# A change to a kernel

A Trainium2 kernel in raw Bass. Each change is traced through the code before it is run; then its result is given, and at the end why.

## The reference

~~~python
import numpy as np
import jax
import jax.numpy as jnp
def _softmax(x, axis=-1):
    return jax.nn.softmax(x, axis=axis)
def _gelu(x):
    return jax.nn.gelu(x, approximate=True)
def _silu(x):
    return jax.nn.silu(x)
def _sigmoid(x):
    return jax.nn.sigmoid(x)
def _layernorm(x, axis=-1, eps=1e-05):
    m = jnp.mean(x, axis=axis, keepdims=True)
    v = jnp.var(x, axis=axis, keepdims=True)
    return (x - m) / jnp.sqrt(v + eps)
def _scatter_add(tgt, idx, src, axis=0):
    return tgt.at[idx].add(src)
def _segment_sum(src, seg, n):
    return jax.ops.segment_sum(src, seg, n)
kernel_name = 'mk_adj_preln_d1_adj_r2_e39c36'
def setup_inputs(seed: int=0):
    np.random.seed(seed)
    _w = jnp.asarray
    def _rec_inputs():
        import jax
        import jax.numpy as jnp
        _gk = jax.random.key(seed)
        x = -0.0005207 + 1.001 * jax.random.normal(jax.random.fold_in(_gk, 1), (4096, 128), jnp.float32)
        _w = (1.0 + jnp.arange(4096, dtype=jnp.float32)) ** (-0.5)
        _w = _w / _w.mean()
        _pij = jnp.clip(0.00390625 * _w[:, None] * _w[None, :], 0.0, 1.0)
        _a = jax.random.uniform(jax.random.fold_in(_gk, 2), (4096, 4096)) < _pij
        adj = _a.astype(jnp.int32)
        return (x, adj)
    x, adj = _rec_inputs()
    def _L0_gnn_setup():
        import jax, jax.numpy as jnp
        import numpy as np
        ALPHA = 0.2
        NEG_INF = -9000000000000000.0
        key = jax.random.key(seed)
        k1, k2, k3, k4 = jax.random.split(key, 4)
        N, F_in, F_out = (4096, 128, 128)
        x = jax.random.normal(k1, (N, F_in), dtype=jnp.float32)
        adj = jax.random.randint(k2, (N, N), 0, 2, dtype=jnp.int32)
        W = jax.random.normal(k3, (F_in, F_out), dtype=jnp.float32) * (1.0 / np.sqrt(F_in))
        a = jax.random.normal(k4, (2 * F_out, 1), dtype=jnp.float32) * 0.05
        return {'x': x, 'adj': adj, 'W': W, 'a': a}
    _L0_gnn_all = _L0_gnn_setup()
    _L0_gnn_in = {k: v for k, v in _L0_gnn_all.items() if k in ('W', 'a')}
    del _L0_gnn_all
    return {'x': x, 'adj': adj, 'L0_gnn_W': _L0_gnn_in['W'], 'L0_gnn_a': _L0_gnn_in['a']}
def reference(x, adj, L0_gnn_W, L0_gnn_a):
    import jax
    import jax.numpy as jnp
    def _L0_gnn_ref(x, adj, W, a):
        import jax, jax.numpy as jnp
        import numpy as np
        ALPHA = 0.2
        NEG_INF = -9000000000000000.0
        h = x @ W
        F_out = h.shape[1]
        a1 = a[:F_out, 0]
        a2 = a[F_out:, 0]
        s1 = h @ a1
        s2 = h @ a2
        e = jax.nn.leaky_relu(s1[:, None] + s2[None, :], negative_slope=ALPHA)
        scores = jnp.where(adj > 0, e, NEG_INF)
        attention = jax.nn.softmax(scores, axis=1)
        h_prime = attention @ h
        return jax.nn.elu(h_prime)
    h = jnp.maximum(_layernorm(x, axis=-1), 0.0)
    x = x + _L0_gnn_ref(h, adj, L0_gnn_W, L0_gnn_a)
    return x
_drawn_inputs = setup_inputs
def setup_inputs(seed=0):
    import zlib
    import numpy as np
    out = dict(_drawn_inputs(seed))
    spreads = {}
    factors = {}
    for name, (base, spread) in spreads.items():
        noise = np.random.default_rng([zlib.crc32(name.encode()), seed]).standard_normal(out[name].shape)
        drawn = base * np.exp(spread * noise) if base else spread * noise
        out[name] = jnp.asarray(drawn.astype(out[name].dtype))
    for name, factor in factors.items():
        out[name] = (out[name] * factor).astype(out[name].dtype)
    return out
~~~

## The kernel

This version passes the check below. Lines that stand in the diff are not repeated here, as marked.

~~~python
import concourse.bass as bass
from concourse import mybir
from contextlib import ExitStack
def gat_kernel(nc: bass.Bass, x: bass.AP, adj: bass.AP, adjT: bass.AP, W: bass.AP, wT: bass.AP, a: bass.AP,
               out: bass.AP):
    import math
    fp32 = mybir.dt.float32
    fp16 = mybir.dt.float16
    bf16 = mybir.dt.bfloat16
    i32 = mybir.dt.int32
    ALU = mybir.AluOpType
    ACT = mybir.ActivationFunctionType
    AX = mybir.AxisListType
    P = 128
    N, F = x.shape
    T = N // P
    GT = 4
    G = T // GT
    GC = GT * P
    CT = 8
    C = T // CT
    ST = 8
    S = T // ST
    SC = ST * P
    HB = ST // 2
    PB = 2
    Q = T // PB
    PC = PB * SC
    R = 8
    MR = 4
    WR = 8
    D = F + 1
    EPS = 1e-5
    SLOPE = 0.2
    NEG = -9000000000000000.0
    LIFT = 2.0 ** 96
# ... lines 37 to 42 stand in the diff
    x_v = x.rearrange("(p t) f -> p t f", p=P)
    out_v = out.rearrange("(p t) f -> p t f", p=P)
    adj_v = adj.rearrange("(p t) n -> t p n", p=P)
    ctx = ExitStack()
    with ctx:
        def sb(name, shape, dt=fp32):
            return ctx.enter_context(nc.sbuf_tensor(name, shape, dt))
        def sem(name):
            return ctx.enter_context(nc.semaphore(name))
        xs = sb("xs", [P, T, F])
        ww = sb("ww", [P, F + 2])
        wT_sb = sb("wT_sb", [P, F])
        a_sb = sb("a_sb", [P, 2])
        ident = sb("ident", [P, P])
        ones = sb("ones", [P, P])
        bst = sb("bst", [P, T, 6])
# ... lines 59 to 64 stand in the diff
        rest = sb("rest", [P, D])
        hsum_part = sb("hsum_part", [P, 3, D], bf16)
        hsum_rows = sb("hsum_rows", [96, D], bf16)
# ... lines 68 to 77 stand in the diff
        flag = sb("flag", [P, 1], i32)
        cqf = sb("cqf", [P, 2, T])
        cqp = sb("cqp", [P, 2, T])
        vf = sb("vf", [P, T])
        cp = sb("cp", [P, N])
        gf = sb("gf", [P, 2, GT, D])
        gs = sb("gs", [P, T, 2 * D], fp16)
        ring = sb("ring", [P, R, PC], i32)
        mask = sb("mask", [P, MR, PC], bf16)
        w = sb("w", [P, WR, SC])
        XN = 4
        xn = w[:, 0:2, :].rearrange("p b (g k f) -> p (b g) k f", g=2, k=GT)
        yT = w[:, 2, :].rearrange("p (g n) -> p g n", g=2)
        acc = sb("acc", [P, ST, D])
        rt = sb("rt", [P, ST])
        res = sb("res", [P, ST, F])
        en = sb("en", [P, ST, F])
        late = w[:, 7, :]
        row_adj = ring[:, 0:2, :].rearrange("p k n -> p (k n)")
        scores = w[:, 0:4, :].rearrange("p b n -> p (b n)")
        penalty = ring[:, 2:4, :].rearrange("p k n -> p (k n)").bitcast(fp32)
        scores_t = scores.rearrange("p (q t) -> p t q", t=T)
        s2_bc = cp[:, :]
        s2_bc_t = cp[:, :].rearrange("p (q t) -> p t q", t=T)
        probs_T = late[:, 0:GC]
        g_hp = late[:, GC:GC + F]
        g_en = late[:, GC + F:GC + 2 * F]
        g_res = late[:, GC + 2 * F:GC + 3 * F]
        g_cols = late[:, GC + 3 * F:GC + 3 * F + 4]
        neg_max, den = g_cols[:, 0:1], g_cols[:, 1:2]
        ps = ctx.enter_context(nc.psum_tensor("ps", [P, 8, 512], fp32))
        cqp16 = cqp[:, :, :].bitcast(fp16).rearrange("p c (n h) -> p c n h", h=2)
        w16 = [w[:, k, :].bitcast(fp16).rearrange("p (n h) -> p n h", h=2) for k in range(WR)]
        x_in = [sem(f"x_in{c}") for c in range(C)]
# ... lines 112 to 117 stand in the diff
        ww_ready = sem("ww_ready")
        norm_ready = sem("norm_ready")
        dve_step = sem("dve_step")
        act_step = sem("act_step")
        pool_step = sem("pool_step")
        var_ready = sem("var_ready")
        std_ready = sem("std_ready")
        rstd_ready = sem("rstd_ready")
        xn_pool = sem("xn_pool")
        xn_dve = sem("xn_dve")
        xT_ready = sem("xT_ready")
        yT_ready = sem("yT_ready")
        h_mm = sem("h_mm")
        h_ready = sem("h_ready")
        ysum_ready = sem("ysum_ready")
        hsum_mm = sem("hsum_mm")
        hsum_ready = sem("hsum_ready")
# ... lines 135 to 143 stand in the diff
        cq_hi = sem("cq_hi")
        cq_ready = sem("cq_ready")
        c_turned = sem("c_turned")
        c_act = sem("c_act")
        c_dve = sem("c_dve")
        gf_ready = sem("gf_ready")
        g_hi = sem("g_hi")
        g_ready = sem("g_ready")
        mask_ready = sem("mask_ready")
        w_ready = sem("w_ready")
        w_used = sem("w_used")
        acc_done = sem("acc_done")
        hi_copied = sem("hi_copied")
        acc_ready = sem("acc_ready")
        fin_step = sem("fin_step")
        min_ready = sem("min_ready")
        en_ready = sem("en_ready")
        res_ready = sem("res_ready")
        gen_col = sem("gen_col")
        gen_row = sem("gen_row")
        gen_s2 = sem("gen_s2")
        gen_adj = sem("gen_adj")
        gen_step = sem("gen_step")
        gen_scores = sem("gen_scores")
        gen_probs = sem("gen_probs")
        gen_turned = sem("gen_turned")
        gen_copied = sem("gen_copied")
        gen_num = sem("gen_num")
        gen_min = sem("gen_min")
        gen_exp = sem("gen_exp")
        gen_res = sem("gen_res")
        gen_out = sem("gen_out")
        block = ctx.enter_context(nc.Block())
        def chosen(eng):
            eng.wait_ge(flag_ready, 1)
            return eng.value_load(flag[0:1, 0:1], min_val=0, max_val=1)
        @block.sync
        def _(sp):
            for c in range(C):
                sp.dma_start(xs[:, c * CT:(c + 1) * CT, :], x_v[:, c * CT:(c + 1) * CT, :]).then_inc(x_in[c], 16)
            for k in range(R):
                sp.dma_start(ring[:, k, :], adjT[k]).then_inc(adj_in[k], 16)
            general = chosen(sp)
            with sp.If(general == 0):
                with sp.Fori(1, S * Q // R) as r:
# ... lines 189 to 194 stand in the diff
                sp.dma_start(row_adj, adj_v[0]).then_inc(gen_adj, 16)
                with sp.Fori(1, T) as t:
                    sp.wait_ge(gen_scores, t)
                    sp.dma_start(row_adj, adj_v[t]).then_inc(gen_adj, 16)
        @block.gpsimd
        def _(pool):
            nc.gpsimd.memset(ident[:, :], 0.0).then_inc(ident_zero, 1)
            pool.wait_ge(ident_zero, 1)
            nc.gpsimd.affine_select(out=ident[:, :], in_=ident[:, :], compare_op=ALU.not_equal, fill=1.0,
                                    base=0, pattern=[[-1, P]], channel_multiplier=1).then_inc(ident_ready, 1)
            nc.gpsimd.memset(ones[:, :], 1.0)
# ... lines 206 to 218 stand in the diff
                    pool.wait_ge(g_ready, u - 1)
                for k in range(GT):
                    t = u * GT + k
                    last = nc.gpsimd.tensor_scalar(gf[:, u % 2, k, :], hs[:, t, 0:D], vf[:, t:t + 1], GSCALE,
                                                   ALU.mult, ALU.mult)
                last.then_inc(gf_ready, 1)
                pool.wait_ge(g_hi, u + 1)
# ... lines 226 to 232 stand in the diff
                for u in range(1, G):
                    g_unit(u)
                pool.wait_ge(hsum_ready, 1)
                steps = [0]
                def step(ins):
                    steps[0] += 1
                    ins.then_inc(pool_step, 1)
                    pool.wait_ge(pool_step, steps[0])
                step(nc.gpsimd.tensor_copy(hsum_part[:, 0, :], hsum[:, :]))
                step(nc.gpsimd.tensor_tensor(rest[:, :], hsum[:, :], hsum_part[:, 0, :], ALU.subtract))
                step(nc.gpsimd.tensor_copy(hsum_part[:, 1, :], rest[:, :]))
                step(nc.gpsimd.tensor_tensor(rest[:, :], rest[:, :], hsum_part[:, 1, :], ALU.subtract))
                step(nc.gpsimd.tensor_copy(hsum_part[:, 2, :], rest[:, :]))
# ... lines 246 to 255 stand in the diff
                    pool.dma_start(out_v[:, bass.ds(t, 1), :], g_res.unsqueeze(1)).then_inc(gen_out, 16)
                pool.wait_ge(gen_out, 16 * T)
        @block.tensor
        def _(pe):
            def turn(g):
                pe.wait_ge(xn_pool, g + 1)
                pe.wait_ge(xn_dve, g + 1)
                if g >= 2:
                    pe.wait_ge(yT_ready, g - 1)
# ... lines 265 to 273 stand in the diff
                if g + 1 < G:
                    turn(g + 1)
                pe.wait_ge(yT_ready, g + 1)
                if g >= 2:
                    pe.wait_ge(h_ready, g - 1)
                for k in range(GT):
                    last = nc.tensor.matmul(ps[:, 2 + 2 * (g % 2) + k // 2, (k % 2) * 256:(k % 2) * 256 + F + 2],
                                            yT[:, g % 2, k * P:(k + 1) * P], ww[:, :], start=True, stop=True)
# ... lines 282 to 294 stand in the diff
                    last = nc.tensor.transpose(ps[:, g, k * P:(k + 1) * P], cqp[:, 0, t:t + 1].to_broadcast([P, P]),
                                               ident[:, :])
                last.then_inc(c_turned, 1)
            pe.wait_ge(ysum_ready, 1)
# ... lines 299 to 306 stand in the diff
                        pe.wait_ge(g_ready, jb // GT + 1)
                    if first and jb == T - 1:
                        pe.wait_ge(hrows_ready, 1)
                    pe.wait_ge(w_ready, s * T + (jb + 1))
                    for i in range(ST):
                        if jb == 0 and not first and i % HB == 0:
                            pe.wait_ge(acc_ready, (s - 1) * 2 + (i // HB + 1))
                        hi = w16[jb % WR][:, i * P:(i + 1) * P, 1]
                        lo = w16[jb % WR][:, i * P:(i + 1) * P, 0]
                        nc.tensor.matmul(ps[:, i, 0:2 * D], hi, gs[:, jb, :], start=(jb == 0), stop=False)
                        if jb == T - 1:
                            nc.tensor.matmul(ps[:, i, 0:D], tiny[:, :], hsum_rows[:, :], start=False, stop=False)
                        last = nc.tensor.matmul(ps[:, i, 0:D], lo, gs[:, jb, 0:D], start=False,
                                                stop=(jb == T - 1))
                        if jb == T - 1 and i % HB == HB - 1:
                            last.then_inc(acc_done, 1)
                    if jb < T - 1:
                        last.then_inc(w_used, 1)
            general = chosen(pe)
            with pe.If(general == 0):
                super_tile(0, True)
                with pe.Fori(1, S) as s:
                    super_tile(s, False)
            with pe.If(general == 1):
                with pe.Fori(0, T) as t:
                    pe.wait_ge(gen_col, t + 1)
                    nc.tensor.matmul(ps[:, 0, 0:P], square[:, :], ident[:, :], start=True, stop=True).then_inc(gen_row, 1)
                with pe.Fori(0, T) as t:
                    pe.wait_ge(gen_probs, t + 1)
                    for g in range(G):
                        for k in range(GT):
                            last = nc.tensor.transpose(ps[:, 0, k * P:(k + 1) * P], scores_t[:, g * GT + k, :],
                                                       ident[:, :])
                        last.then_inc(gen_turned, 1)
                        pe.wait_ge(gen_copied, t * G + (g + 1))
                        for k in range(GT):
                            j = g * GT + k
                            last = nc.tensor.matmul(ps[:, 1, 0:F], probs_T[:, k * P:(k + 1) * P], hs[:, j, 0:F],
                                                    start=(j == 0), stop=(j == T - 1))
                    last.then_inc(gen_num, 1)
        @block.scalar
        def _(act):
            act.dma_start(wT_sb[:, :], wT).then_inc(w_in, 16)
            act.dma_start(ww[:, 0:F], W).then_inc(w_in, 16)
            act.dma_start(a_sb[:, :], a).then_inc(w_in, 16)
            def deviations(c):
                act.wait_ge(var_ready, c + 1)
                nc.scalar.activation(std[:, c * CT:(c + 1) * CT], mv[:, c * CT:(c + 1) * CT, 1], ACT.Sqrt,
                                     bias=EPS).then_inc(std_ready, 1)
            def read_h(g):
# ... lines 357 to 365 stand in the diff
                if g >= 2:
                    act.wait_ge(h_mm, g - 1)
                nc.scalar.activation(yT[:, g % 2, :], ps[:, g % 2, :], ACT.Relu,
                                     accum_out=ysum[:, g:g + 1]).then_inc(yT_ready, 1)
# ... lines 370 to 379 stand in the diff
                                 scale=SLOPE - 1.0).then_inc(act_step, 1)
            act.wait_ge(act_step, 1)
            nc.scalar.mul(cqp16[:, :, :, 1], cqf[:, :, :], TRUNC).then_inc(cq_hi, 1)
            nc.scalar.activation(vf[:, :], sc[:, :, 1], ACT.Exp, bias=neg_m2[:, :]).then_inc(v_ready, 1)
# ... lines 384 to 417 stand in the diff
                pieces(0, True)
                with act.Fori(1, S) as s:
                    pieces(s, False)
                copy_high(S - 1)
                exponential(S - 1)
            with act.If(general == 1):
                with act.Fori(0, T) as t:
                    act.wait_ge(gen_scores, t + 1)
                    nc.scalar.activation(scores, scores, ACT.Exp, bias=neg_max, accum_out=den).then_inc(gen_probs, 1)
                    for g in range(G):
                        act.wait_ge(gen_turned, t * G + (g + 1))
                        nc.scalar.copy(probs_T, ps[:, 0, :]).then_inc(gen_copied, 1)
                    act.wait_ge(gen_min, t + 1)
                    nc.scalar.activation(g_en, g_en, ACT.Exp).then_inc(gen_exp, 1)
        @block.vector
        def _(dve):
            steps = [0]
            def step(ins):
# ... lines 436 to 501 stand in the diff
                    dve.wait_ge(mask_ready, s * Q + (q + 1))
                if jb >= WR:
                    dve.wait_ge(w_used, s * (T - 1) + (jb - WR + 1))
                elif not first and jb < WR - 1:
                    dve.wait_ge(w_used, (s - 1) * (T - 1) + (T - WR + jb + 1))
                elif not first:
                    dve.wait_ge(acc_done, s * 2)
                nc.vector.scalar_tensor_tensor(
                    w[:, jb % WR, :], cp[:, bass.ds(s * SC, SC)], cqp[:, 1, jb:jb + 1],
                    mask[:, q % MR, (jb % PB) * SC:(jb % PB + 1) * SC], ALU.max, ALU.min).then_inc(w_ready, 1)
# ... lines 512 to 540 stand in the diff
            general = chosen(dve)
            with dve.If(general == 0):
                blocks(0, True)
# ... lines 544 to 549 stand in the diff
                    nc.vector.tensor_copy(square[:, :], sc[:, bass.ds(t, 1), 1].to_broadcast([P, P])).then_inc(gen_col, 1)
                    dve.wait_ge(gen_row, t + 1)
                    nc.vector.tensor_copy(s2_bc_t[:, bass.ds(t, 1), :],
                                          ps[:, 0, 0:P].unsqueeze(1)).then_inc(gen_s2, 1)
                    dve.wait_ge(gen_s2, t + 1)
                STEPS = 7
                def row_tile(t, first):
                    done = [0]
                    def gstep(ins):
                        done[0] += 1
                        ins.then_inc(gen_step, 1)
                        dve.wait_ge(gen_step, t * STEPS + done[0])
                    dve.wait_ge(gen_adj, 16 * (t + 1))
                    nc.vector.tensor_scalar(penalty, row_adj, 0.0, NEG, ALU.is_le, ALU.mult)
                    gstep(nc.vector.tensor_scalar(scores, s2_bc, sc[:, bass.ds(t, 1), 0], None, ALU.add))
                    gstep(nc.vector.scalar_tensor_tensor(scores, scores, SLOPE, scores, ALU.mult, ALU.max))
                    gstep(nc.vector.tensor_tensor(scores, scores, penalty, ALU.add))
                    gstep(nc.vector.reduce_max(g_cols[:, 2:3], scores, AX.X))
                    nc.vector.tensor_scalar(neg_max, g_cols[:, 2:3], -1.0, None, ALU.mult).then_inc(gen_scores, 1)
                    dve.wait_ge(gen_probs, t + 1)
                    gstep(nc.vector.reciprocal(g_cols[:, 3:4], den))
                    dve.wait_ge(gen_num, t + 1)
                    if not first:
                        dve.wait_ge(gen_out, 16 * t)
                    gstep(nc.vector.tensor_scalar(g_hp, ps[:, 1, 0:F], g_cols[:, 3:4], None, ALU.mult))
                    nc.vector.tensor_scalar(g_en, g_hp, 0.0, None, ALU.min).then_inc(gen_min, 1)
                    dve.wait_ge(gen_exp, t + 1)
                    gstep(nc.vector.scalar_tensor_tensor(g_hp, g_hp, 0.0, g_en, ALU.max, ALU.add))
                    nc.vector.scalar_tensor_tensor(g_res.unsqueeze(1), g_hp.unsqueeze(1), -1.0,
                                                   xs[:, bass.ds(t, 1), :], ALU.add, ALU.add).then_inc(gen_res, 1)
                row_tile(0, True)
                with dve.Fori(1, T) as t:
                    row_tile(t, False)
    return nc
def kernel(x, adj, L0_gnn_W, L0_gnn_a):
    import numpy as _np
    import concourse.bacc as _bacc
    from concourse import mybir as _mybir
    from concourse.bass_utils import run_bass_kernel_spmd as _run
    nc = _bacc.Bacc("TRN2", target_bir_lowering=False, num_devices=1)
    x, adj, W, a = (_np.asarray(v) for v in (x, adj, L0_gnn_W, L0_gnn_a))
    blocks = adj.reshape(128, 4, 8, 128, 16, 2).transpose(1, 4, 3, 5, 2, 0).reshape(64, 128, 2048)
    arrays = {
        "x": _np.ascontiguousarray(x),
        "adj": _np.ascontiguousarray(adj),
        "adjT": _np.ascontiguousarray(blocks),
        "W": _np.ascontiguousarray(W),
        "wT": _np.ascontiguousarray(W.T),
        "a": _np.ascontiguousarray(a.reshape(2, 128).T),
    }
    args = [nc.dram_tensor(f"in_{n}", v.shape, _mybir.dt.from_np(v.dtype), kind="ExternalInput").ap()
            for n, v in arrays.items()]
    args.append(nc.dram_tensor("out", x.shape, _mybir.dt.float32, kind="ExternalOutput").ap())
    gat_kernel(nc, *args)
    r = _run(nc, [{f"in_{n}": v for n, v in arrays.items()}], core_ids=[0])
    return r.results[0]["out"]
~~~

## The check

Each version is built for the chip and then run in the instruction-level simulator with its race detector on. The run must end, and the outputs must be finite and agree with the reference within bounds. A version can fail by a data race, a semaphore race, a deadlock, NaN or inf, wrong values, a read of memory that it has not written, or a refusal by the build. The simulator fills memory that was never written with NaN and refuses most reads of bytes that still belong to an earlier tile. The race detector takes semaphore waits and drains, with what follows from them, as order. Queue order serves between TensorE's matmuls and transposes, except in the row-tile case below; on another engine it does not order a compute instruction's write after an earlier compute instruction's read, whatever the distance. It also counts as data races, when nothing orders them, two engines on one PSUM bank and 32-partition quadrant, reads included; two matmuls from different row tiles of one tiling mode into one bank and quadrant; and two Pool instructions in which different Q7 cores both read or both write the same 16 partitions, the cores being counted from each operand's start partition. A wait on an engine's compute instruction covers its earlier compute instructions. Most reads of SBUF or PSUM bytes last written under another tensor's name are refused, padding included.

## Change 1, to the kernel above

~~~diff
--- before.py
+++ after.py
@@ -37,6 +37,7 @@
     LOGTOP = 12 * math.log(2.0)
     GSCALE = 1024.0
     TRUNC = 1.0 - 2.0 ** -11
+    WARM = 24
     TINY = 2.0 ** -80
     WINDOW = -100.0
     NORM2_MAX, NORM2_MIN = 30.0, 2.0 ** -8
@@ -59,6 +60,7 @@
         mv = sb("mv", [P, T, 2])
         std = sb("std", [P, T])
         rstd = sb("rstd", [P, T])
+        shift = sb("shift", [P, T])
         ysum = sb("ysum", [P, G + 1])
         square = sb("square", [P, P])
         hsum = sb("hsum", [P, D])
@@ -68,10 +70,9 @@
         tiny = sb("tiny", [96, P], bf16)
         hs = sb("hs", [P, T, F + 2])
         sc = sb("sc", [P, T, 2])
-        st = sb("st", [P, 4])
-        m5 = sb("m5", [P, 1])
-        diag = sb("diag", [4, 4])
-        mx = sb("mx", [P, 4])
+        st = sb("st", [P, 3])
+        m5 = sb("m5", [P, 3])
+        mx = sb("mx", [P, 3])
         bias_cq = sb("bias_cq", [P, 1])
         neg_m2 = sb("neg_m2", [P, 1])
         viol = sb("viol", [P, 4])
@@ -112,6 +113,7 @@
         w_in = sem("w_in")
         adj_in = [sem(f"adj_in{k}") for k in range(R)]
         out_done = sem("out_done")
+        last_out = sem("last_out")
         ident_zero = sem("ident_zero")
         ident_ready = sem("ident_ready")
         wa_mm = sem("wa_mm")
@@ -135,9 +137,12 @@
         hrows_ready = sem("hrows_ready")
         st_ready = sem("st_ready")
         st_t = sem("st_t")
-        diag_ready = sem("diag_ready")
+        max_ready = sem("max_ready")
         mx_mm = sem("mx_mm")
         bias_ready = sem("bias_ready")
+        bn_step = sem("bn_step")
+        mx_read = sem("mx_read")
+        ones_col = sem("ones_col")
         flag_ready = sem("flag_ready")
         ones_ready = sem("ones_ready")
         v_ready = sem("v_ready")
@@ -189,6 +194,11 @@
                     for k in range(R):
                         sp.wait_ge(mask_ready, r * R + (k - R + 1))
                         sp.dma_start(ring[:, k, :], adjT[r * R + k]).then_inc(adj_in[k], 16)
+                for half in range(2):
+                    sp.wait_ge(res_ready, (S - 1) * 2 + half + 1)
+                    t = (S - 1) * ST + half * HB
+                    sp.dma_start(out_v[:, t:t + HB, :], res[:, half * HB:(half + 1) * HB, :]).then_inc(last_out, 16)
+                sp.wait_ge(last_out, 32)
             with sp.If(general == 1):
                 for k in range(R):
                     sp.wait_ge(adj_in[k], 16)
@@ -206,13 +216,13 @@
             nc.gpsimd.memset(tiny[:, :], TINY / 32)
             nc.gpsimd.memset(hsum[:, F:D], float(N)).then_inc(ones_ready, 1)
             for g in range(G):
-                pool.wait_ge(rstd_ready, g // 2 + 1)
+                pool.wait_ge(rstd_ready, 2 * (g // 2 + 1))
                 if g >= XN:
                     pool.wait_ge(xT_ready, g - XN + 1)
                 for k in range(GT - 1):
                     t = g * GT + k
-                    last = nc.gpsimd.tensor_scalar(xn[:, g % XN, k, :], xs[:, t, :], mv[:, t, 0:1],
-                                                   rstd[:, t:t + 1], ALU.subtract, ALU.mult)
+                    last = nc.gpsimd.tensor_scalar(xn[:, g % XN, k, :], xs[:, t, :], rstd[:, t:t + 1],
+                                                   shift[:, t:t + 1], ALU.mult, ALU.add)
                 last.then_inc(xn_pool, 1)
             def g_unit(u):
                 if u >= 2:
@@ -226,7 +236,7 @@
                 nc.gpsimd.tensor_tensor(gs[:, u * GT:(u + 1) * GT, D:2 * D], gf[:, u % 2, :, :],
                                         gs[:, u * GT:(u + 1) * GT, 0:D], ALU.subtract).then_inc(g_ready, 1)
             pool.wait_ge(v_ready, 1)
-            pool.wait_ge(cq_ready, 1)
+            pool.wait_ge(ones_col, 1)
             g_unit(0)
             general = chosen(pool)
             with pool.If(general == 0):
@@ -246,10 +256,10 @@
                 for k in range(3):
                     last = nc.gpsimd.tensor_copy(hsum_rows[32 * k:32 * k + 32, :], hsum_part[32 * k:32 * k + 32, k, :])
                 last.then_inc(hrows_ready, 1)
-                with pool.Fori(0, S) as s:
-                    pool.wait_ge(res_ready, s + 1)
+                with pool.Fori(0, S - 1) as s:
+                    pool.wait_ge(res_ready, s * 2 + 2)
                     pool.dma_start(out_v[:, bass.ds(s * ST, ST), :], res[:, :, :]).then_inc(out_done, 16)
-                pool.wait_ge(out_done, 16 * S)
+                pool.wait_ge(out_done, 16 * (S - 1))
             with pool.If(general == 1):
                 with pool.Fori(0, T) as t:
                     pool.wait_ge(gen_res, t + 1)
@@ -265,9 +275,11 @@
                 for k in range(GT):
                     last = nc.tensor.transpose(ps[:, g % 2, k * P:(k + 1) * P], xn[:, g % XN, k, :], ident[:, :])
                 last.then_inc(xT_ready, 1)
+            pe.wait_ge(ident_ready, 1)
+            for k in range(WARM):
+                nc.tensor.transpose(ps[:, 7, 0:P], ident[:, :], ident[:, :])
             pe.wait_ge(w_in, 48)
             nc.tensor.matmul(ps[:, 7, 0:2], wT_sb[:, :], a_sb[:, :], start=True, stop=True).then_inc(wa_mm, 1)
-            pe.wait_ge(ident_ready, 1)
             turn(0)
             pe.wait_ge(ww_ready, 1)
             for g in range(G):
@@ -282,13 +294,13 @@
                 last.then_inc(h_mm, 1)
             pe.wait_ge(st_ready, 1)
             pe.wait_ge(norm_ready, 1)
-            nc.tensor.transpose(ps[0:4, 0, 0:P], st[:, :], ident[:, :]).then_inc(st_t, 1)
-            pe.wait_ge(diag_ready, 1)
-            pe.wait_ge(ones_ready, 1)
-            nc.tensor.matmul(ps[:, 6, 0:4], ones[0:4, :], diag[:, :], start=True, stop=True).then_inc(mx_mm, 1)
+            nc.tensor.transpose(ps[0:3, 6, 0:P], st[:, :], ident[:, :]).then_inc(st_t, 1)
+            pe.wait_ge(max_ready, 1)
+            nc.tensor.matmul(ps[:, 7, 0:3], m5[0:3, 0:1].to_broadcast([3, P]), ident[0:3, 0:3], start=True,
+                             stop=True).then_inc(mx_mm, 1)
             pe.wait_ge(cq_ready, 1)
             pe.wait_ge(h_ready, G)
-            pe.wait_ge(bias_ready, 1)
+            pe.wait_ge(mx_read, 1)
             for g in range(G):
                 for k in range(GT):
                     t = g * GT + k
@@ -299,8 +311,8 @@
             pe.wait_ge(c_dve, 1)
             nc.tensor.matmul(ps[:, 0, 0:F], square[:, :], ww[:, 0:F], start=True, stop=True).then_inc(hsum_mm, 1)
             pe.wait_ge(hsum_ready, 1)
-            pe.wait_ge(c_dve, 2)
-            pe.wait_ge(c_act, 6)
+            pe.wait_ge(c_dve, 4)
+            pe.wait_ge(c_act, 4)
             def super_tile(s, first):
                 for jb in range(T):
                     if first and jb % GT == 0:
@@ -357,9 +369,15 @@
                 act.wait_ge(h_mm, g + 1)
                 v = ps[:, 2 + 2 * (g % 2):4 + 2 * (g % 2), :].rearrange("p b (k c) -> p (b k) c", k=2)
                 nc.scalar.copy(hs[:, g * GT:(g + 1) * GT, :], v[:, :, 0:F + 2]).then_inc(h_ready, 1)
+            def sanitise(s, q, first):
+                act.wait_ge(adj_in[q % R], 16 * (s * (Q // R) + (q // R + 1)))
+                if not (first and q < MR):
+                    act.wait_ge(w_ready, (s * Q + (q - MR + 1)) * PB)
+                nc.scalar.activation(mask[:, q % MR, :], ring[:, q % R, :], ACT.Relu,
+                                     scale=LIFT).then_inc(mask_ready, 1)
             deviations(0)
             act.wait_ge(w_in, 48)
-            nc.scalar.activation(square[:, :], wT_sb[:, :], ACT.Square, accum_out=st[:, 3:4]).then_inc(norm_ready, 1)
+            nc.scalar.activation(square[:, :], wT_sb[:, :], ACT.Square, accum_out=st[:, 2:3]).then_inc(norm_ready, 1)
             deviations(1)
             for g in range(G):
                 act.wait_ge(xT_ready, g + 1)
@@ -370,10 +388,11 @@
                 if g % 2 == 0 and g // 2 + 2 < C:
                     deviations(g // 2 + 2)
                 if g == 4:
-                    nc.scalar.activation(m5[0:1, :], std[0:1, 0:1], ACT.Exp, scale=0.0)
+                    nc.scalar.activation(rt[0:1, 0:1], std[0:1, 0:1], ACT.Exp, scale=0.0)
                 if g >= 1:
                     read_h(g - 1)
             read_h(G - 1)
+            sanitise(0, 0, True)
             act.wait_ge(bias_ready, 1)
             nc.scalar.activation(cqf[:, 0, :], sc[:, :, 0], ACT.Exp, bias=bias_cq[:, :], scale=1.0 - SLOPE)
             nc.scalar.activation(cqf[:, 1, :], sc[:, :, 1], ACT.Exp, bias=bias_cq[:, :],
@@ -384,34 +403,32 @@
             def g_high(u):
                 act.wait_ge(gf_ready, u + 1)
                 nc.scalar.copy(gs[:, u * GT:(u + 1) * GT, 0:D], gf[:, u % 2, :, :]).then_inc(g_hi, 1)
-            def sanitise(s, q, first):
-                act.wait_ge(adj_in[q % R], 16 * (s * (Q // R) + (q // R + 1)))
-                if not (first and q < MR):
-                    act.wait_ge(w_ready, (s * Q + (q - MR + 1)) * PB)
-                nc.scalar.activation(mask[:, q % MR, :], ring[:, q % R, :], ACT.Relu,
-                                     scale=LIFT).then_inc(mask_ready, 1)
-            for g in range(1, G):
+            for g in range(1, G, 2):
                 act.wait_ge(c_turned, g + 1)
-                if g < 7:
-                    nc.scalar.copy(cp[:, g * GC:(g + 1) * GC], ps[:, g, :]).then_inc(c_act, 1)
+                nc.scalar.copy(cp[:, g * GC:(g + 1) * GC], ps[:, g, :]).then_inc(c_act, 1)
                 if g == 1:
                     g_high(0)
+                if g == 5:
+                    sanitise(0, 1, True)
             def copy_high(s):
                 for half in range(2):
                     act.wait_ge(acc_done, s * 2 + (half + 1))
                     b = half * HB
                     nc.scalar.copy(acc[:, b:b + HB, :], ps[:, b:b + HB, 0:D]).then_inc(hi_copied, 1)
             def exponential(s):
-                act.wait_ge(min_ready, s + 1)
-                nc.scalar.activation(en[:, :, :], en[:, :, :], ACT.Exp).then_inc(en_ready, 1)
+                for half in range(2):
+                    b = half * HB
+                    act.wait_ge(min_ready, s * 2 + (half + 1))
+                    nc.scalar.activation(en[:, b:b + HB, :], en[:, b:b + HB, :], ACT.Exp).then_inc(en_ready, 1)
             def pieces(s, first):
                 for q in range(Q):
                     if first and q % 2 == 1 and q // 2 + 1 < G:
                         g_high(q // 2 + 1)
-                    sanitise(s, q, first)
+                    if not first or q >= 2:
+                        sanitise(s, q, first)
                     if q == 1 and not first:
                         copy_high(s - 1)
-                    if q == 4 and not first:
+                    if q == 3 and not first:
                         exponential(s - 1)
             general = chosen(act)
             with act.If(general == 0):
@@ -436,66 +453,72 @@
                 steps[0] += 1
                 ins.then_inc(dve_step, 1)
                 dve.wait_ge(dve_step, steps[0])
-            def stats(c):
+            def moments(c):
                 dve.wait_ge(x_in[c], 16)
                 for t in range(c * CT, (c + 1) * CT):
-                    last = nc.vector.bn_stats(bst[:, t, :], xs[:, t, :])
-                step(last)
+                    nc.vector.bn_stats(bst[:, t, :], xs[:, t, :]).then_inc(bn_step, 1)
+            def aggregate(c):
+                dve.wait_ge(bn_step, (c + 1) * CT)
                 for t in range(c * CT, (c + 1) * CT):
                     last = nc.vector.bn_aggr(mv[:, t, :], bst[:, t, :])
                 last.then_inc(var_ready, 1)
             def normalise(c):
+                cols = slice(c * CT, (c + 1) * CT)
                 dve.wait_ge(std_ready, c + 1)
-                nc.vector.reciprocal(rstd[:, c * CT:(c + 1) * CT], std[:, c * CT:(c + 1) * CT]).then_inc(rstd_ready, 1)
-                dve.wait_ge(rstd_ready, c + 1)
+                nc.vector.reciprocal(rstd[:, cols], std[:, cols]).then_inc(rstd_ready, 1)
+                dve.wait_ge(rstd_ready, 2 * c + 1)
+                nc.vector.scalar_tensor_tensor(shift[:, cols], mv[:, cols, 0], -1.0, rstd[:, cols], ALU.mult,
+                                               ALU.mult).then_inc(rstd_ready, 1)
                 for g in (2 * c, 2 * c + 1):
                     if g >= XN:
                         dve.wait_ge(xT_ready, g - XN + 1)
                     t = g * GT + GT - 1
                     nc.vector.tensor_scalar(xn[:, g % XN, GT - 1, :], xs[:, t, :], mv[:, t, 0:1],
                                             rstd[:, t:t + 1], ALU.subtract, ALU.mult).then_inc(xn_dve, 1)
-            stats(0)
-            stats(1)
-            normalise(0)
-            dve.wait_ge(wa_mm, 1)
-            nc.vector.tensor_copy(ww[:, F:F + 2], ps[:, 7, 0:2]).then_inc(ww_ready, 1)
-            stats(2)
-            normalise(1)
-            stats(3)
-            normalise(2)
-            normalise(3)
+            moments(0)
+            aggregate(0)
+            for c in range(1, C):
+                moments(c)
+                if c == 2:
+                    dve.wait_ge(wa_mm, 1)
+                    nc.vector.tensor_copy(ww[:, F:F + 2], ps[:, 7, 0:2]).then_inc(ww_ready, 1)
+                normalise(c - 1)
+                aggregate(c)
+            normalise(C - 1)
             dve.wait_ge(h_ready, G)
-            nc.vector.tensor_copy(sc[:, :, :], hs[:, :, F:F + 2])
-            nc.vector.reduce_max(st[:, 0:2], hs[:, :, F:F + 2].rearrange("p t c -> p c t"), AX.X)
-            step(nc.vector.tensor_reduce(m5[:, :], hs[:, :, F + 1], AX.X, ALU.min))
-            nc.vector.tensor_scalar(st[:, 2:3], m5[:, :], -1.0, None, ALU.mult).then_inc(st_ready, 1)
-            nc.vector.memset(hs[:, :, F:D], 1.0)
+            nc.vector.tensor_reduce(m5[:, 1:2], hs[:, :, F + 1], AX.X, ALU.min)
+            nc.vector.reduce_max(m5[:, 2:3], hs[:, :, F], AX.X)
+            step(nc.vector.reduce_max(st[:, 1:2], hs[:, :, F + 1], AX.X))
+            nc.vector.scalar_tensor_tensor(st[:, 0:1], m5[:, 1:2], -1.0, m5[:, 2:3], ALU.mult,
+                                           ALU.max).then_inc(st_ready, 1)
+            nc.vector.tensor_copy(sc[:, :, :], hs[:, :, F:F + 2]).then_inc(dve_step, 1)
+            steps[0] += 1
             dve.wait_ge(st_t, 1)
-            step(nc.vector.reduce_max(m5[0:4, :], ps[0:4, 0, 0:P], AX.X))
-            nc.vector.tensor_scalar(diag[:, :], ident[0:4, 0:4], m5[0:4, :], None, ALU.mult).then_inc(diag_ready, 1)
+            nc.vector.reduce_max(m5[0:3, 0:1], ps[0:3, 6, 0:P], AX.X).then_inc(max_ready, 1)
             dve.wait_ge(mx_mm, 1)
-            step(nc.vector.tensor_copy(mx[:, :], ps[:, 6, 0:4]))
-            step(nc.vector.tensor_tensor(viol[:, 0:1], mx[:, 0:1], mx[:, 2:3], ALU.max))
-            nc.vector.tensor_scalar(bias_cq[:, :], viol[:, 0:1], SLOPE - 1.0, LOGTOP, ALU.mult, ALU.add)
-            nc.vector.tensor_scalar(neg_m2[:, :], mx[:, 1:2], -1.0, None, ALU.mult).then_inc(bias_ready, 1)
-            step(nc.vector.tensor_tensor(viol[:, 1:2], viol[:, 0:1], mx[:, 1:2], ALU.add))
-            nc.vector.tensor_scalar(viol[:, 1:2], viol[:, 1:2], 1.0 - SLOPE, -WINDOW, ALU.mult, ALU.add)
-            nc.vector.tensor_scalar(viol[:, 2:3], mx[:, 3:4], -NORM2_MAX, None, ALU.add)
-            step(nc.vector.tensor_scalar(viol[:, 3:4], mx[:, 3:4], -1.0, NORM2_MIN, ALU.mult, ALU.add))
+            nc.vector.tensor_scalar(bias_cq[:, :], ps[:, 7, 0:1], SLOPE - 1.0, LOGTOP, ALU.mult, ALU.add)
+            nc.vector.tensor_scalar(neg_m2[:, :], ps[:, 7, 1:2], -1.0, None, ALU.mult).then_inc(bias_ready, 1)
+            nc.vector.tensor_copy(mx[:, :], ps[:, 7, 0:3]).then_inc(mx_read, 1)
             dve.wait_ge(cq_hi, 1)
             nc.vector.tensor_tensor(cqp16[:, :, :, 0], cqf[:, :, :], cqp16[:, :, :, 1], ALU.subtract).then_inc(cq_ready, 1)
-            step(nc.vector.reduce_max(m5[:, :], viol[:, 1:4], AX.X))
-            nc.vector.tensor_scalar(flag[:, :], m5[:, :], 0.0, None, ALU.is_gt).then_inc(flag_ready, 1)
+            dve.wait_ge(mx_read, 1)
+            step(nc.vector.tensor_tensor(viol[:, 0:1], mx[:, 0:1], mx[:, 1:2], ALU.add))
+            nc.vector.tensor_scalar(viol[:, 1:2], viol[:, 0:1], 1.0 - SLOPE, -WINDOW, ALU.mult, ALU.add)
+            nc.vector.tensor_scalar(viol[:, 2:3], mx[:, 2:3], -NORM2_MAX, None, ALU.add)
+            step(nc.vector.tensor_scalar(viol[:, 3:4], mx[:, 2:3], -1.0, NORM2_MIN, ALU.mult, ALU.add))
+            step(nc.vector.reduce_max(viol[:, 0:1], viol[:, 1:4], AX.X))
+            nc.vector.tensor_scalar(flag[:, :], viol[:, 0:1], 0.0, None, ALU.is_gt).then_inc(flag_ready, 1)
+            nc.vector.memset(hs[:, :, F:D], 1.0).then_inc(ones_col, 1)
             step(nc.vector.reduce_sum(ysum[:, G:G + 1], ysum[:, 0:G], AX.X))
             nc.vector.tensor_copy(square[:, :], ysum[:, G:G + 1].to_broadcast([P, P])).then_inc(ysum_ready, 1)
-            dve.wait_ge(c_turned, 1)
-            nc.vector.tensor_copy(cp[:, 0:GC], ps[:, 0, :]).then_inc(c_dve, 1)
+            for g in range(0, G, 2):
+                dve.wait_ge(c_turned, g + 1)
+                nc.vector.tensor_copy(cp[:, g * GC:(g + 1) * GC], ps[:, g, :]).then_inc(c_dve, 1)
             dve.wait_ge(hsum_mm, 1)
             dve.wait_ge(ones_ready, 1)
             nc.vector.tensor_copy(hsum[:, 0:F], ps[:, 0, 0:F]).then_inc(hsum_ready, 1)
-            dve.wait_ge(c_turned, G)
-            nc.vector.tensor_copy(cp[:, (G - 1) * GC:G * GC], ps[:, G - 1, :]).then_inc(c_dve, 1)
             dve.wait_ge(c_act, 1)
+            dve.wait_ge(c_dve, 4)
             def weights(s, jb, first):
                 q = jb // PB
                 if jb % PB == 0:
@@ -512,29 +535,36 @@
             def add_low(s):
                 for half in range(2):
                     dve.wait_ge(hi_copied, s * 2 + (half + 1))
-                    b = half * HB
-                    nc.vector.tensor_tensor(acc[:, b:b + HB, :], acc[:, b:b + HB, :], ps[:, b:b + HB, D:2 * D],
-                                            ALU.add).then_inc(acc_ready, 1)
-                dve.wait_ge(acc_ready, s * 2 + 2)
-                nc.vector.reciprocal(rt[:, :], acc[:, :, F]).then_inc(fin_step, 1)
-                dve.wait_ge(fin_step, s * 3 + 1)
-                nc.vector.tensor_tensor(acc[:, :, 0:F], acc[:, :, 0:F], rt[:, :].unsqueeze(2).to_broadcast([P, ST, F]),
-                                        ALU.mult).then_inc(fin_step, 1)
-                dve.wait_ge(fin_step, s * 3 + 2)
-                nc.vector.tensor_scalar(en[:, :, :], acc[:, :, 0:F], 0.0, None, ALU.min).then_inc(min_ready, 1)
+                    b = slice(half * HB, (half + 1) * HB)
+                    nc.vector.tensor_tensor(acc[:, b, :], acc[:, b, :], ps[:, b, D:2 * D], ALU.add).then_inc(acc_ready, 1)
+            def scale(s):
+                for half in range(2):
+                    b = slice(half * HB, (half + 1) * HB)
+                    dve.wait_ge(acc_ready, s * 2 + (half + 1))
+                    nc.vector.reciprocal(rt[:, b], acc[:, b, F]).then_inc(fin_step, 1)
+                    dve.wait_ge(fin_step, s * 6 + (2 * half + 1))
+                    nc.vector.tensor_tensor(acc[:, b, 0:F], acc[:, b, 0:F],
+                                            rt[:, b].unsqueeze(2).to_broadcast([P, HB, F]), ALU.mult).then_inc(fin_step, 1)
+                    dve.wait_ge(fin_step, s * 6 + (2 * half + 2))
+                    nc.vector.tensor_scalar(en[:, b, :], acc[:, b, 0:F], 0.0, None, ALU.min).then_inc(min_ready, 1)
             def finish(s):
-                dve.wait_ge(en_ready, s + 1)
-                nc.vector.scalar_tensor_tensor(acc[:, :, 0:F], acc[:, :, 0:F], 0.0, en[:, :, :], ALU.max,
-                                               ALU.add).then_inc(fin_step, 1)
-                dve.wait_ge(fin_step, s * 3 + 3)
-                nc.vector.scalar_tensor_tensor(res[:, :, :], acc[:, :, 0:F], -1.0, xs[:, bass.ds(s * ST, ST), :],
-                                               ALU.add, ALU.add).then_inc(res_ready, 1)
+                for half in range(2):
+                    b = slice(half * HB, (half + 1) * HB)
+                    dve.wait_ge(en_ready, s * 2 + (half + 1))
+                    nc.vector.scalar_tensor_tensor(acc[:, b, 0:F], acc[:, b, 0:F], 0.0, en[:, b, :], ALU.max,
+                                                   ALU.add).then_inc(fin_step, 1)
+                    dve.wait_ge(fin_step, s * 6 + (5 + half))
+                    nc.vector.scalar_tensor_tensor(res[:, b, :], acc[:, b, 0:F], -1.0,
+                                                   xs[:, bass.ds(s * ST + half * HB, HB), :],
+                                                   ALU.add, ALU.add).then_inc(res_ready, 1)
             def blocks(s, first):
                 for jb in range(T):
                     weights(s, jb, first)
-                    if not first and jb == 2:
+                    if not first and jb == 1:
                         add_low(s - 1)
-                    if not first and jb == 12:
+                    if not first and jb == 4:
+                        scale(s - 1)
+                    if not first and jb == 14:
                         finish(s - 1)
                 if not first:
                     dve.wait_ge(out_done, 16 * s)
@@ -544,6 +574,7 @@
                 with dve.Fori(1, S) as s:
                     blocks(s, False)
                 add_low(S - 1)
+                scale(S - 1)
                 finish(S - 1)
             with dve.If(general == 1):
                 with dve.Fori(0, T) as t:
~~~

### Trace

Step 1. The hunks, in order.
- WARM = 24 and a new `shift` [P,T] are added.
- `st` becomes [P,3], `m5` becomes [P,3], `mx` becomes [P,3], and `diag` goes.
- New semaphores are last_out, max_ready, bn_step, mx_read and ones_col; diag_ready goes.
- SP ships the last super tile in two halves under last_out.
- Pool normalises with rstd/shift, waits ones_col instead of cq_ready, and ships S-1 tiles.
- PE gets 24 warm transposes into bank 7. The statistics transpose moves to bank 6 and the broadcast matmul to bank 7.
- PE waits mx_read, c_dve 4 and c_act 4.
- ACT moves sanitise(0,0) and sanitise(0,1) early, copies the odd cp groups, and runs the exponential in halves at q == 3. The Exp preload writes rt[0:1,0:1].
- DVE has moments/aggregate/normalise, reordered statistics, even cp groups, and add_low/scale/finish by halves at jb 1, 4 and 14.

Step 2. Constants: T=32, G=8, C=4, S=4, Q=16, XN=4. DVE order is moments0, aggregate0, moments1, normalise0, aggregate1, moments2, ww, normalise1, aggregate2, moments3, normalise2, aggregate3, normalise3. Can the start-up lock? ACT deviations(1) needs var_ready 2, which follows normalise0, which needs std_ready 1 from deviations(0). deviations(2), at ACT g=0, needs var_ready 3. That follows normalise1 (std_ready 2, already given) and wa_mm, for which PE needs only ident_ready and w_in. deviations(3), at g=2, needs var_ready 4, hence normalise2 with std_ready 3 and xT_ready 1 and 2. turn(0) and turn(1) use xn_dve 1 and 2 from normalise0. normalise3 needs xT_ready 3 and 4, whose xn come from normalise1. Every wait has an earlier supplier.

Step 3. Same-engine reads in this phase. bn_aggr reads bst after bn_step (c+1)*8, one increment per bn_stats. The shift instruction reads mv, which DVE wrote with no direct wait. However, `dve.wait_ge(std_ready, c + 1)` follows ACT's wait on var_ready c+1, so the write is ordered. It also reads rstd, under the wait on 2c+1; the counts run 2c+1, 2c+2. Pool waits `2 * (g // 2 + 1)`, that is 2 for g=0,1 and 8 for g=6,7, so both rstd and shift are complete. x*rstd + (-mean*rstd) equals the old value up to rounding.

Step 4. Warm transposes write ps[:,7,0:128] before the wa matmul, all on PE, where queue order serves. DVE reads bank 7 only after wa_mm, and turn uses banks 0 and 1. PE writes bank 7 again after st_ready, long after ww_ready. Closed.

Step 5. The statistics. st[:,0:1] = max(-min s2, max s1), st[:,1:2] = max s2, st[:,2:3] = norm from ACT. The m5 columns are read after `step(...)`, whose wait covers both earlier reduces. PE waits st_ready and norm_ready, so all three columns are written. Bank 6 has no earlier user, since h uses 2 to 5. DVE reduces ps[0:3,6] into m5[0:3,0:1]. Then out[p,j] = sum over k of m5[k]*ident[k,j] = m5[j], a correct broadcast. The stationary operand is a step-0 broadcast, K=3, M=128. Is that legal? A step of 0 along the free dimension leaves dim 0 stepping one row, which is the rule the Trainium skill gives in "SBUF — State Buffer" for an operand's partitions. The output is 3 fp32 columns at the start of one bank. No other row tile meets it in bank 7.

Step 6. bias_cq and neg_m2 read one PSUM input each, with immediates. bias_ready sits on the second and covers the first. PE's next write to banks 6 and 7 follows mx_read, the last DVE read there. The viol chain: viol0 is stepped, viol1 reads it, viol3 is stepped and covers 1 and 2, and the reduce into viol0 is stepped before flag. With W columns of squared norm near 1 and small scores, the flag is 0.

Step 7. The sc copy increments dve_step without a wait, and `steps[0] += 1` keeps the count: reduce 1, copy 2, viol0 3. ACT reads sc after bias_ready, a later DVE instruction. The memset of hs[:, :, F:D] comes after steps at 3 and above, so the reads of hs columns F and F+1 are ordered before it. Pool reads hs[:, t, 0:D] after ones_col and vf after v_ready. The removed ones_ready wait on PE guarded `ones`, no longer read there; `tiny` is reached through hrows_ready from Pool.

Step 8. cp copies. DVE takes 0,2,4,6 (c_dve 4) and ACT 1,3,5,7 (c_act 4). Bank 0 is overwritten by the hsum matmul after c_dve 1, the g=0 copy. No bank is shared by two engines. DVE waits c_act 1 only; super tile 0 reads cp columns 0:1024, groups 0 and 1. Groups 3, 5 and 7 are needed from s=1 on. mask_ready 3 comes from sanitise(0,2), after all ACT copies, so they are covered.

Step 9. Early sanitise. sanitise(0,0) and (0,1) wait adj_in[0] and [1] and fill mask slots 0 and 1, and pieces skips q<2 when first. mask_ready stays one per q. In the general branch, SP's DMA into row_adj (ring 0:2) waits for the flag and adj_in but for nothing after sanitise(0,1), which comes on ACT after c_turned 6. That is a real unordered pair, but only under flag 1, which Step 6 says these inputs do not take. sanitise(0,0) precedes cq_hi and so is ordered either way.

Step 10. Steady loop, s=1. ACT: sanitise q=0,1, copy_high(0), q=2,3, exponential(0). sanitise(1,3) needs w_ready 32, already given by s=0. DVE: weights 0,1, add_low(0), weights 2..4, scale(0). weights(1,4) needs mask_ready 19 (q=2), given before ACT blocks in exponential, and w_used 29, from PE's s=0 work. scale then gives min_ready 1 and 2. No cycle. weights(1,7) waits acc_done 2, already given.

Step 11. fin_step counts: scale gives 6s+1,2,3,4 with waits 2*half+1 and 2*half+2; finish gives 6s+5 and 6, with waits 5+half. They match for s=0 and s=3 (up to 24). en is rewritten after finish's waits. rt's preload by ACT is ordered by the many ACT waits before. ACT overwrites acc in copy_high(s-1) after sanitise(s,1) waited w_ready 32s-4, past weights(s-1,27), hence after finish at jb 14. The tail copy_high(3) follows w_ready 120, jb 23 of s=3, again after finish(2).

Step 12. res and output. Pool iterations 0..2 wait res_ready 2,4,6 and give out_done 16,32,48. blocks(3) ends on out_done 48, then finish(3) writes res. SP waits 7 and 8 and sends rows 24:28 and 28:32. last_out is waited only at 32, the full total, so sharing it between two DMAs does not matter.

Step 13. Weighing. The riskiest new access on the executed path is ACT's acc overwrite against the later finish, closed by `act.wait_ge(w_ready, (s * Q + (q - MR + 1)) * PB)`. The ring race sits in an untaken branch. Small doubt remains over the 3-column fp32 matmul with its broadcast operand. The forecast is a pass.

Verdict before the run: it passes the check (chance of passing: 88 in 100).

### Result

The version failed with a data race.

~~~text
RaceCondition: Single-core race (core 0)
READ(ring) without proper synchronization with prior op WRITE(ring) that updates gen_adj to 16, but this READ only waited on gen_adj >= 0. The prior op is SDMA packets on HWDGE queue of SP (qSPDynamicHW) engines 0,1,2,3,4,5,6,7,8,9,10,11,12,13,14,15 (#12 on engine 0).
Prior Instruction I-178 :  SP DMACopy wait:S[adj_in7]>=16 out=[dt.int32@ring_set:[[16384, 128], [1, 4096]]] in=[dt.int32@in_adj_set:[[131072, 128], [1, 4096]]] queue=qSPDynamicHW mode=Copy oob_is_err=True cce_op=AluOpType.bypass single_packet=False ant_dge_precooked=True  update:S[gen_adj]+=16
Current Instruction I-1933 : ACT Activation wait:S[adj_in1]>=16 out=[dt.bfloat16@mask_set+2048:[[8192, 128], [1, 2048]]] in=[dt.int32@ring_set+2048:[[16384, 128], [1, 2048]], 0, 79228162514264340000000000000, 0] func=ActivationFunctionType.Relu  update:S[mask_ready]++1
~~~

## Trying a fix

Step 9 found this pair: I-178 is the `row_adj` DMA, waiting `adj_in7` 16, and I-1933 is `sanitise(0, 1, True)`, reading ring offset 2048 after `adj_in1` 16. SP must also wait for that read, counted by `mask_ready` 2.

~~~diff
--- before.py
+++ after.py
@@ -203,4 +203,5 @@
                 for k in range(R):
                     sp.wait_ge(adj_in[k], 16)
+                sp.wait_ge(mask_ready, 2)
                 sp.dma_start(row_adj, adj_v[0]).then_inc(gen_adj, 16)
                 with sp.Fori(1, T) as t:
~~~

ACT raises `mask_ready` to 2 only when both early reads of ring slots 0 and 1 are complete, so the `row_adj` DMA follows them. Both reads precede `chosen(act)` and need only `adj_in` and `c_turned`, so SP's new wait should not deadlock. In the general branch `cp` is still guarded through PE's `c_act` 4 and `c_dve` 4. What remains is a second fault in that branch that the first one hid. Chance of passing: 88 in 100.

The patched version passed the check.

The run confirms that one wait on SP cures the fault; the patched version was not run on a chip. It gives up the overlap of the first `row_adj` load with the ACT work up to `sanitise(0, 1, True)`. "need only `adj_in` and `c_turned`" is false: ACT's queue first passes waits such as `bias_ready` and `gf_ready`. These too are met before any `general` branch. Moving the second read back into ACT's `general == 0` arm would also mend it.

## Why change 1 failed

The rule comes from the check: a write and another engine's read of the same bytes need a wait between them. What the trace missed is that the general branch runs. `WINDOW = -100.0`, and `viol[:, 1:2]` becomes `viol[:, 0:1]` times `1.0 - SLOPE` plus `-WINDOW`, that is 0.8·v + 100. This is positive unless v is -125 or below. Here v adds the largest `s2` to a value no smaller than minus the smallest `s2`, so it is not negative, and the flag is 1.

The flag does not depend on `sanitise(0, 1, True)`, which the change hoisted above ACT's branch. Before the change, ACT read the ring only inside its `general == 0` branch, so SP's waits on the flag and on `adj_in[k]` were enough.

On a chip the overlap is real, but the code shows that the general branch never reads `mask`. A torn value there would not reach the output (not run).

The trace in hindsight. Step 9 found the very pair, "a real unordered pair, but only under flag 1", and then closed it on Step 6: "With W columns of squared norm near 1 and small scores, the flag is 0." Step 6 looked at the magnitudes and never put the value of `WINDOW` into `-WINDOW`. Small scores leave the sum close to 100, well above 0.

Step 13 repeated the error with "an untaken branch" and named an `acc` overwrite in the `general == 0` branch as the riskiest access. Steps 10 to 12 traced only that branch, which these inputs do not take. Apart from the SP DMA, no step followed the general branch, which does run. Step 9's claim that slot 0 is ordered holds: the flag follows `cq_hi`, which follows `sanitise(0, 0, True)` on ACT.

To carry over. When a change hoists a read above a runtime branch, order it against the first write to those bytes in each arm. Before calling an arm untaken, evaluate the flag with the printed constants and their signs.
